# A change to a kernel

A Trainium2 kernel in Tile. Each change is traced through the code before it is run; then its result is given, and at the end why.

## The inputs

From the reference program:

~~~python
kernel_name = 'mk_adj_resnorm_d2_adj_768_a76b01'
~~~

The reference program's inputs, by name, type and shape:

~~~text
x: float32 [128, 64, 768]
adj: bool [128, 64, 64]
L0_gnn_W: float32 [12, 768, 64]
L0_gnn_b: float32 [64]
L0_gnn_w_src: float32 [12, 64, 1]
L0_gnn_w_dst: float32 [12, 64, 1]
L0_gnn_H_w: float32 [768, 768]
L0_gnn_H_b: float32 [768]
L1_gnn_Wq: float32 [768, 768]
L1_gnn_bq: float32 [768]
L1_gnn_Wk: float32 [768, 768]
L1_gnn_bk: float32 [768]
L1_gnn_Wv: float32 [768, 768]
L1_gnn_bv: float32 [768]
L1_gnn_Wf: float32 [768, 768]
L1_gnn_bf: float32 [768]
~~~

## The kernel

This version passes the check below.

~~~python
import math
from contextlib import ExitStack
import concourse.bass as bass
import concourse.tile as tile
from concourse import mybir
from concourse._compat import with_exitstack
from concourse.masks import make_identity
F32 = mybir.dt.float32
U8 = mybir.dt.uint8
AF = mybir.ActivationFunctionType
ALU = mybir.AluOpType
AX = mybir.AxisListType
PSUM = bass.MemoryType.PSUM
DRAM = bass.MemoryType.DRAM
P = 128
N = 64
D = 768
KC = D // P
KH = KC // 2
HALF = D // 2
H0, E0 = 12, 64
H1, E1 = 6, 128
BANK = 512
EP = E0 + 2
LEAKY = 0.2
EPS = 1e-5
NEG = -float(2**60)
X11, X12, X21, X22, S1, S2, S3, S4 = range(8)
W11, W21, W22, T1, T2, T3, N4 = range(7)
TURNS = (
    ("P1", 0, X11, W11),
    ("P6", 1, S2, T2),
    ("P2", 0, X12, W21),
    ("P7", 1, S3, T3),
    ("P5", 2, S1, T1),
    ("P4", 1, X22, N4),
    ("P3", 2, S4, W22),
)
class Beat:
    def __init__(self):
        self.lines = []
        self.soon = []
        self.due = None
    def start(self, line, after=0):
        self.lines.append([after, line])
    def product(self, emit, then):
        emit()
        self.tick()
        self.due = then
    def tick(self):
        due, self.due = self.due, None
        soon, self.soon = self.soon, []
        if due:
            due()
        for work in soon:
            work()
        for line in list(self.lines):
            if line[0] > 0:
                line[0] -= 1
                continue
            wait = next(line[1], None)
            if wait is None:
                self.lines.remove(line)
            else:
                line[0] = wait - 1
    def until(self, there):
        while not there():
            self.tick()
    def drain(self):
        while self.due or self.soon or self.lines:
            self.tick()
@with_exitstack
def two_layers(
    ctx: ExitStack,
    tc: tile.TileContext,
    x: bass.AP,
    xT: bass.AP,
    adj: bass.AP,
    w0: bass.AP,
    b0: bass.AP,
    w_src: bass.AP,
    w_dst: bass.AP,
    h_w: bass.AP,
    h_b: bass.AP,
    wq: bass.AP,
    bq: bass.AP,
    wk: bass.AP,
    bk: bass.AP,
    wv: bass.AP,
    bv: bass.AP,
    wf: bass.AP,
    bf: bass.AP,
    out: bass.AP,
):
    nc = tc.nc
    n_tiles = x.shape[0] // P
    n_quads = n_tiles // 4
    n_pairs = n_tiles // 2
    beat = Beat()
    const = ctx.enter_context(tc.tile_pool(name="const", bufs=1))
    wpool = ctx.enter_context(tc.tile_pool(name="weights", bufs=3))
    dram = ctx.enter_context(tc.tile_pool(name="dram", bufs=1, space=DRAM))
    dense = ctx.enter_context(tc.tile_pool(name="dense", bufs=4, space=PSUM))
    tiny = ctx.enter_context(tc.tile_pool(name="tiny", bufs=3))
    def sb(pool, shape, tag, name, bufs=None, dtype=F32):
        return pool.tile(shape, dtype, tag=tag, name=name, bufs=bufs)
    ident = const.tile([P, P], F32, name="ident")
    make_identity(nc, ident)
    power = const.tile([P, 1], F32, name="power")
    nc.vector.memset(power, -0.5)
    three = const.tile([P, 1], F32, name="three")
    nc.vector.memset(three, 3.0)
    bv_sb = const.tile([P, KC], F32, name="bv_sb")
    bq_sb = const.tile([P, H1], F32, name="bq_sb")
    bk_sb = const.tile([P, H1], F32, name="bk_sb")
    def prepared(w, name, queue, engine):
        t = sb(wpool, [P, 7, KH, HALF], "w", name)
        blocks = w.rearrange("(k c p) (m n) -> k m p c n", k=2, p=P, m=2)
        for at, k, m in ((W11, 0, 0), (W21, 1, 0), (W22, 1, 1), (T3, 0, 1)):
            queue.dma_start(t[:, at], blocks[k, m])
        yield t
        engine.tensor_tensor(t[:, T1], t[:, T3], t[:, W11], ALU.subtract)
        yield
        engine.tensor_tensor(t[:, T2], t[:, W22], t[:, T1], ALU.subtract)
        yield
        engine.tensor_tensor(t[:, T3], t[:, W22], t[:, T3], ALU.subtract)
        engine.tensor_tensor(t[:, N4], t[:, W21], t[:, T2], ALU.subtract)
    def at_once(steps):
        t = next(steps)
        for _ in steps:
            pass
        return t
    def heads(ap, n):
        return ap.rearrange("p (h e) -> p h e", h=n)
    def over_heads(ap, n):
        return ap.unsqueeze(1).to_broadcast([P, n, ap.shape[1]])
    def per_head(ap, k):
        return ap.unsqueeze(2).to_broadcast([P, ap.shape[1], k])
    def row(w, name, pool):
        t = pool.tile([P, w.shape[0]], F32, name=name)
        nc.sync.dma_start(t, w.partition_broadcast(P))
        return t
    def sums_of_tokens(engine, s, b11, b12, b21, b22):
        engine.tensor_tensor(s[:, 0], b21, b22, ALU.add)
        engine.tensor_tensor(s[:, 1], s[:, 0], b11, ALU.subtract)
        yield 1
        engine.tensor_tensor(s[:, 2], b11, b21, ALU.subtract)
        engine.tensor_tensor(s[:, 3], b12, s[:, 1], ALU.subtract)
    def by_token(name, blocks, w, reads):
        sums = [sb(dense, [P, BANK], "dense", f"{name}{i}") for i in range(3)]
        begun = set()
        for what, to, xb, wb in TURNS:
            ps = sums[to][:, 0:HALF]
            def emit():
                for c in range(KH):
                    nc.tensor.matmul(
                        ps,
                        lhsT=blocks[xb][:, c, :],
                        rhs=w[:, wb, c, :],
                        start=(c == 0 and to not in begun),
                        stop=(c == KH - 1),
                        skip_group_check=True,
                    )
            read = reads[what]
            beat.product(emit, lambda read=read, ps=ps: read(ps))
            begun.add(to)
    def variance_to_scale(y, eps, name):
        stats = tiny.tile([P, 2, nc.vector.BN_STATS_DIM], F32, tag="stats", name=f"st_{name}")
        for i in range(2):
            nc.vector.bn_stats(stats[:, i, :], y[:, i * HALF : (i + 1) * HALF])
        mv = tiny.tile([P, nc.vector.BN_AGGR_DIM], F32, tag="mv", name=f"mv_{name}")
        nc.vector.bn_aggr(mv, stats.rearrange("p a b -> p (a b)"))
        rs = tiny.tile([P, 2], F32, tag="rs", name=f"rs_{name}")
        nc.vector.tensor_scalar(rs[:, 0:1], mv[:, 1:2], eps, None, ALU.add)
        nc.vector.tensor_scalar(rs[:, 1:2], mv[:, 0:1], -1.0, None, ALU.mult)
        yield rs
        nc.gpsimd.tensor_tensor(rs[:, 0:1], rs[:, 0:1], power, ALU.pow)
        nc.gpsimd.tensor_tensor(rs[:, 1:2], rs[:, 1:2], rs[:, 0:1], ALU.mult)
    x1_there = [dram.tile([P, D], F32, name=f"x1_there_{t}") for t in range(n_tiles)]
    v_there = [dram.tile([P, D], F32, name=f"v_there_{t}") for t in range(n_tiles)]
    ops_there = [dram.tile([P, 2, 7 * KH, P], F32, name=f"ops_there_{q}") for q in range(n_quads)]
    def phase_a(pa, ps_a, dst_pool):
        w0_sb = at_once(prepared(w0, "w0_sb", nc.scalar, nc.vector))
        def load_xT(p):
            t = sb(pa, [P, KC, 2, P], "xT", f"xT_{p}", 1)
            nc.sync.dma_start(t, xT[:, p])
            return [t[:, 0:KH, 0], t[:, KH:KC, 0], t[:, 0:KH, 1], t[:, KH:KC, 1]]
        def x_blocks(p):
            b = load_xT(p)
            s = sb(pa, [P, 4, KH, P], "sx", f"sx_{p}", 1)
            yield 3
            yield from sums_of_tokens(nc.gpsimd, s, *b)
            blocks[p] = b + [s[:, i] for i in range(4)]
        blocks = {}
        beat.start(x_blocks(0))
        w_dst_sb = row(w_dst, "w_dst_sb", pa)
        w_src_sb = row(w_src, "w_src_sb", pa)
        b0_sb = row(b0, "b0_sb", pa)
        h_b_sb = row(h_b, "h_b_sb", pa)
        h_w_sb = at_once(prepared(h_w, "h_w_sb", nc.scalar, nc.gpsimd))
        nc.sync.dma_start(bv_sb, bv.rearrange("(c p) -> p c", p=P))
        nc.sync.dma_start(bq_sb, bq.rearrange("(c p) -> p c", p=P))
        nc.sync.dma_start(bk_sb, bk.rearrange("(c p) -> p c", p=P))
        wv_sb = at_once(prepared(wv, "wv_sb", nc.scalar, nc.gpsimd))
        step_b = pa.tile([P, HALF], F32, name="step_b")
        nc.gpsimd.tensor_tensor(step_b, h_b_sb[:, 0:HALF], h_b_sb[:, HALF:D], ALU.subtract)
        def tmp(name):
            return sb(pa, [P, D], "tmp", name, 8)
        def part(name):
            return sb(pa, [P, HALF], "part", name, 8)
        def tiles_of(p):
            return 4 * (p // 2) + p % 2, 4 * (p // 2) + p % 2 + 2
        def hidden(p, A, B):
            for S in (A, B):
                t = S["t"]
                S["h"] = sb(pa, [P, H0, EP], "h", f"h_{t}", 3)
                S["th"] = tmp(f"th_{t}")
                nc.gpsimd.memset(S["h"][:, :, E0 : E0 + 1], 1.0)
            u = {}
            def h_of(S, m):
                return S["h"][:, 6 * m : 6 * m + 6, 0:E0]
            def th_of(S, m):
                return heads(S["th"][:, m * HALF : (m + 1) * HALF], 6)
            def half_done(S, m):
                beat.soon.append(lambda: nc.scalar.activation(th_of(S, m), h_of(S, m), AF.Tanh))
            def p1(ps):
                u[1] = part(f"h1_{p}")
                nc.scalar.copy(u[1], ps)
            def p6(ps):
                u[2] = part(f"h2_{p}")
                nc.vector.tensor_tensor(u[2], u[1], ps, ALU.add)
            def p2(ps):
                nc.scalar.copy(h_of(A, 0), heads(ps, 6))
                nc.scalar.activation(th_of(A, 0), heads(ps, 6), AF.Tanh)
            def p7(ps):
                u[3] = part(f"h3_{p}")
                nc.vector.tensor_tensor(u[3], u[1], ps, ALU.add)
            def p5(ps):
                nc.vector.tensor_tensor(h_of(B, 1), heads(u[3], 6), heads(ps, 6), ALU.add)
                half_done(B, 1)
            def p4(ps):
                nc.vector.tensor_tensor(h_of(B, 0), heads(u[1], 6), heads(ps, 6), ALU.add)
                half_done(B, 0)
                beat.start(attend(B), 1)
            def p3(ps):
                nc.vector.tensor_tensor(h_of(A, 1), heads(u[2], 6), heads(ps, 6), ALU.add)
                half_done(A, 1)
                beat.start(attend(A), 1)
            by_token(f"h_{p}_", blocks[p], w0_sb, dict(P1=p1, P2=p2, P3=p3, P4=p4, P5=p5, P6=p6, P7=p7))
        def gate(p, A, B):
            for S in (A, B):
                t = S["t"]
                S["g"] = sb(pa, [P, D], "gate", f"g_{t}", 2)
                S["x"] = sb(pa, [P, D], "x", f"x_{t}", 2)
                nc.sync.dma_start(S["x"], x[t * P : (t + 1) * P, :])
            u = {}
            def g_of(S, m):
                return S["g"][:, m * HALF : (m + 1) * HALF]
            def done(S):
                g = S["g"]
                def steps():
                    nc.scalar.activation(g, g, AF.Tanh, scale=0.5)
                    yield 1
                    S["xg"] = tmp(f"xg_{S['t']}")
                    nc.scalar.activation(S["xg"], g, AF.Identity, bias=three, scale=-1.0)
                    yield 1
                    nc.gpsimd.tensor_tensor(S["xg"], S["xg"], S["x"], ALU.mult)
                beat.start(steps(), 0)
            def p1(ps):
                u[1] = part(f"g1_{p}")
                nc.vector.tensor_tensor(u[1], h_b_sb[:, HALF:D], ps, ALU.add)
                def more():
                    u[4] = part(f"g4_{p}")
                    nc.gpsimd.tensor_tensor(u[4], u[1], step_b, ALU.add)
                beat.soon.append(more)
            def p6(ps):
                u[2] = part(f"g2_{p}")
                nc.vector.tensor_tensor(u[2], u[1], ps, ALU.add)
            def p2(ps):
                nc.vector.tensor_tensor(g_of(A, 0), h_b_sb[:, 0:HALF], ps, ALU.add)
            def p7(ps):
                u[3] = part(f"g3_{p}")
                nc.vector.tensor_tensor(u[3], u[1], ps, ALU.add)
            def p5(ps):
                nc.vector.tensor_tensor(g_of(B, 1), u[3], ps, ALU.add)
            def p4(ps):
                nc.vector.tensor_tensor(g_of(B, 0), u[4], ps, ALU.add)
                done(B)
            def p3(ps):
                nc.vector.tensor_tensor(g_of(A, 1), u[2], ps, ALU.add)
                done(A)
            by_token(f"g_{p}_", blocks[p], h_w_sb, dict(P1=p1, P2=p2, P3=p3, P4=p4, P5=p5, P6=p6, P7=p7))
        def value(p):
            A, B = tiles_of(p)
            u = {}
            def kept(t, m, name):
                r = part(name)
                to = v_there[t][:, m * HALF : (m + 1) * HALF]
                beat.soon.append(lambda: nc.sync.dma_start(to, r))
                return r
            def p1(ps):
                u[1] = part(f"v1_{p}")
                nc.scalar.copy(u[1], ps)
            def p6(ps):
                u[2] = part(f"v2_{p}")
                nc.vector.tensor_tensor(u[2], u[1], ps, ALU.add)
            def p2(ps):
                nc.scalar.copy(kept(A, 0, f"v11_{p}"), ps)
            def p7(ps):
                u[3] = part(f"v3_{p}")
                nc.vector.tensor_tensor(u[3], u[1], ps, ALU.add)
            def p5(ps):
                nc.vector.tensor_tensor(kept(B, 1, f"v22_{p}"), u[3], ps, ALU.add)
            def p4(ps):
                nc.vector.tensor_tensor(kept(B, 0, f"v21_{p}"), u[1], ps, ALU.add)
            def p3(ps):
                nc.vector.tensor_tensor(kept(A, 1, f"v12_{p}"), u[2], ps, ALU.add)
            by_token(f"v_{p}_", x1_blocks.pop(p), wv_sb, dict(P1=p1, P2=p2, P3=p3, P4=p4, P5=p5, P6=p6, P7=p7))
        def attend(S):
            t, h, th = S["t"], S["h"], S["th"]
            bc = tmp(f"bc_{t}")
            nc.gpsimd.tensor_tensor(bc, th, w_dst_sb, ALU.mult)
            yield 1
            dst = tiny.tile([P, H0], F32, tag="dst", name=f"dst_{t}")
            nc.vector.tensor_reduce(dst, heads(bc, H0), AX.X, ALU.add)
            yield 1
            there = sb(dst_pool, [P, H0], "dst", f"there_{t}", 4)
            nc.sync.dma_start(there, dst)
            for b in range(2):
                rows = slice(b * N, (b + 1) * N)
                nc.sync.dma_start(
                    bc[rows, :],
                    there[rows, :].rearrange("j h -> (j h)").partition_broadcast(N),
                )
            nc.gpsimd.tensor_tensor(th, th, w_src_sb, ALU.mult)
            yield 2
            src = tiny.tile([P, H0], F32, tag="src", name=f"src_{t}")
            nc.vector.tensor_reduce(src, heads(th, H0), AX.X, ALU.add)
            yield 1
            d = tmp(f"d_{t}")
            dh = heads(d, H0)
            nc.gpsimd.tensor_tensor(
                dh, bc.rearrange("p (j h) -> p h j", h=H0), over_heads(S["bias"], H0), ALU.add
            )
            yield 1
            m = tiny.tile([P, H0], F32, tag="m0", name=f"m0_{t}")
            nc.vector.tensor_reduce(m, dh, AX.X, ALU.max)
            nc.vector.tensor_tensor(m, m, src, ALU.add)
            nc.vector.scalar_tensor_tensor(m, m, LEAKY, m, ALU.mult, ALU.max)
            up = tiny.tile([P, H0], F32, tag="up", name=f"up_{t}")
            nc.vector.tensor_tensor(up, src, m, ALU.subtract)
            low = tiny.tile([P, H0], F32, tag="low", name=f"low_{t}")
            nc.vector.scalar_tensor_tensor(low, src, LEAKY, m, ALU.mult, ALU.subtract)
            nc.gpsimd.tensor_tensor(
                h[:, :, 0:E0], h[:, :, 0:E0], over_heads(b0_sb, H0), ALU.add
            )
            yield 1
            e = tmp(f"e_{t}")
            nc.vector.scalar_tensor_tensor(heads(e, H0), dh, LEAKY, per_head(low, N), ALU.mult, ALU.add)
            nc.vector.tensor_tensor(dh, dh, per_head(up, N), ALU.add)
            yield 1
            nc.scalar.activation(e, e, AF.Exp)
            nc.scalar.activation(d, d, AF.Exp)
            hx = sb(pa, [P, 6, EP], "hx", f"hx_{t}", 2)
            hp = h.rearrange("p (c r) e -> p r c e", r=2)
            nc.sync.dma_start(hx[0:N, :, 0 : E0 + 1], hp[N:P, 0, :, 0 : E0 + 1])
            nc.sync.dma_start(hx[N:P, :, 0 : E0 + 1], hp[0:N, 1, :, 0 : E0 + 1])
            yield 1
            nc.vector.tensor_tensor(d, d, e, ALU.max)
            yield 1
            sT_ps = sb(ps_a, [P, 2 * BANK], "turned", f"sT_ps_{t}", 1)
            for c in range(KC):
                nc.tensor.transpose(sT_ps[:, c * P : (c + 1) * P], d[:, c * P : (c + 1) * P], ident)
            yield 1
            sT = tmp(f"sT_{t}")
            nc.scalar.copy(sT, sT_ps[:, 0:D])
            yield 1
            f_ps = sb(ps_a, [P, 2 * BANK], "f", f"f_ps_{t}", 1)
            for hd in range(H0):
                r = hd % 2
                at = r * BANK + hd // 2 * EP
                for b in range(2):
                    rows = slice(r * N, (r + 1) * N)
                    nc.tensor.matmul(
                        f_ps[b * N : (b + 1) * N, at : at + E0 + 1],
                        lhsT=sT[rows, hd // 2 * P + b * N : hd // 2 * P + (b + 1) * N],
                        rhs=(h[rows, hd, 0 : E0 + 1] if r == b else hx[rows, hd // 2, 0 : E0 + 1]),
                        start=True,
                        stop=True,
                    )
                if hd == 5:
                    yield 1
            yield 1
            f_ps = f_ps.rearrange("p (r n) -> p r n", r=2)[:, :, 0 : 6 * EP]
            f_ps = f_ps.rearrange("p r (c e) -> p r c e", c=6)
            r = tiny.tile([P, 2, 6, 1], F32, tag="r0", name=f"r0_{t}")
            nc.vector.reciprocal(r, f_ps[:, :, :, E0 : E0 + 1])
            f = sb(pa, [P, D], "y", f"f_{t}", 3)
            nc.vector.tensor_tensor(
                f.rearrange("p (c r e) -> p r c e", r=2, c=6),
                f_ps[:, :, :, 0:E0],
                r.to_broadcast([P, 2, 6, E0]),
                ALU.mult,
            )
            e = tmp(f"elu_{t}")
            nc.vector.tensor_scalar(e, f, 0.0, None, ALU.min)
            yield 1
            nc.scalar.activation(e, e, AF.Exp)
            yield 1
            nc.vector.scalar_tensor_tensor(f, e, -1.0, f, ALU.add, ALU.max)
            nc.vector.scalar_tensor_tensor(f, S["g"], 1.0, f, ALU.add, ALU.mult)
            nc.vector.tensor_tensor(f, f, S["xg"], ALU.add)
            yield 1
            scale = variance_to_scale(f, 4.0 * EPS, f"0_{t}")
            rs = next(scale)
            yield 1
            next(scale, None)
            yield 1
            nc.scalar.activation(f, f, AF.Identity, bias=rs[:, 1:2], scale=rs[:, 0:1])
            yield 1
            nc.sync.dma_start(x1_there[t], f)
            x1T_ps = sb(ps_a, [P, 2 * BANK], "turned", f"x1T_ps_{t}", 1)
            for c in range(KC):
                nc.tensor.transpose(x1T_ps[:, c * P : (c + 1) * P], f[:, c * P : (c + 1) * P], ident)
            yield 1
            p, side = S["p"], S["side"]
            if p not in x1_all:
                x1_all[p] = sb(pa, [P, 8, KH, P], "x1b", f"x1b_{p}", 1)
            xo = x1_all[p]
            nc.scalar.copy(
                xo[:, 2 * side : 2 * side + 2].rearrange("p k c t -> p (k c t)"), x1T_ps[:, 0:D]
            )
            turned[p] = turned.get(p, 0) + 1
            if turned[p] == 2:
                yield 1
                yield from sums_of_tokens(nc.gpsimd, xo[:, S1 : S4 + 1], *[xo[:, i] for i in range(4)])
                x1_blocks[p] = [xo[:, i] for i in range(8)]
                yield 1
                there = ops_there[p // 2][:, p % 2]
                nc.sync.dma_start(there[:, 0 : 2 * KH], xo[:, 0:2].rearrange("p k c t -> p (k c) t"))
                nc.sync.dma_start(there[:, 2 * KH : 7 * KH], xo[:, 3:8].rearrange("p k c t -> p (k c) t"))
        x1_all, x1_blocks, turned = {}, {}, {}
        def masks(p, A, B):
            a8 = sb(pa, [P, 2, N], "a8", f"a8_{p}", 2, U8)
            q, i = p // 2, p % 2
            nc.sync.dma_start(a8, adj[:, q, i : i + 3 : 2, :])
            bias = sb(pa, [P, 2, N], "bias", f"bias_{p}", 2)
            nc.vector.tensor_scalar(bias, a8, 1.0, -NEG, ALU.subtract, ALU.mult)
            A["bias"], B["bias"] = bias[:, 0, :], bias[:, 1, :]
        beat.drain()
        for p in range(n_pairs):
            ta, tb = tiles_of(p)
            A = {"t": ta, "p": p, "side": 0}
            B = {"t": tb, "p": p, "side": 1}
            masks(p, A, B)
            beat.until(lambda: p in blocks)
            hidden(p, A, B)
            gate(p, A, B)
            blocks.pop(p)
            if p + 1 < n_pairs:
                beat.start(x_blocks(p + 1), 1)
            if p:
                beat.until(lambda: p - 1 in x1_blocks)
                value(p - 1)
        beat.until(lambda: n_pairs - 1 in x1_blocks)
        value(n_pairs - 1)
        beat.drain()
    with (
        tc.tile_pool(name="pa", bufs=1) as pa,
        tc.tile_pool(name="ps_a", bufs=1, space=PSUM) as ps_a,
        tc.tile_pool(name="dst_there", bufs=1, space=DRAM) as dst_pool,
        tc.manual_schedule(),
    ):
        phase_a(pa, ps_a, dst_pool)
    def phase_b(pb, ps_b):
        wq_sb = at_once(prepared(wq, "wq_sb", nc.scalar, nc.vector))
        wk_sb = at_once(prepared(wk, "wk_sb", nc.scalar, nc.gpsimd))
        wf_sb = at_once(prepared(wf, "wf_sb", nc.scalar, nc.gpsimd))
        bf_sb = row(bf, "bf_sb", pb)
        def last_bias():
            for m, parts in enumerate((((0, W11), (1, W21)), ((0, W11), (0, T1), (1, W22)))):
                ps = sb(dense, [P, BANK], "dense", f"bias_ps_{m}")[:, 0:HALF]
                steps = [(k * KH + c, wb, c) for k, wb in parts for c in range(KH)]
                for i, (at, wb, c) in enumerate(steps):
                    nc.tensor.matmul(
                        ps,
                        lhsT=bv_sb[:, at : at + 1].to_broadcast([P, P]),
                        rhs=wf_sb[:, wb, c, :],
                        start=(i == 0),
                        stop=(i == len(steps) - 1),
                    )
                to = bf_sb[:, m * HALF : (m + 1) * HALF]
                nc.vector.tensor_tensor(to, to, ps, ALU.add)
        def part(name):
            return sb(pb, [P, HALF], "part", name, 8)
        def load(q):
            Q = {"q": q}
            ops = sb(pb, [P, 7 * KH, 2, P], "ops", f"ops_{q}", 1)
            for i in range(2):
                nc.sync.dma_start(ops[:, :, i, :], ops_there[q][:, i])
            b = [ops[:, k * KH : (k + 1) * KH].rearrange("p c i t -> p c (i t)") for k in range(7)]
            Q["blocks"] = b[0:2] + [None] + b[2:7]
            a8 = sb(pb, [P, 4, N], "a8", f"a8b_{q}", 2, U8)
            nc.sync.dma_start(a8, adj[:, q])
            bias = sb(pb, [P, 4, N], "bias", f"biasb_{q}", 2)
            nc.vector.tensor_scalar(bias, a8, 1.0, -NEG, ALU.subtract, ALU.mult)
            Q["bias"] = bias
            Q["v"] = []
            for i in range(4):
                v = sb(pb, [P, 2, HALF], "v", f"v_{q}_{i}", 4)
                there = v_there[4 * q + i].rearrange("(b j) n -> j b n", b=2)
                for r in range(2):
                    nc.sync.dma_start(v[r * N : (r + 1) * N], there[:, :, r * HALF : (r + 1) * HALF])
                Q["v"].append(v)
            Q["c"] = [sb(pb, [P, 2, KH, 2, P], "cT", f"cT_{q}_{i}", 3) for i in range(2)]
            return Q
        def by_feature(name, blocks, w, f, b_sb, r):
            sums = [sb(dense, [P, BANK], "dense", f"{name}{i}") for i in range(3)]
            begun = set()
            lo, hi = b_sb[:, f : f + 1], b_sb[:, f + 3 : f + 4]
            T = 2 * P
            u = {}
            def more(i, ps):
                u[i] = part(f"{name}u{i}")[:, 0:T]
                nc.vector.tensor_tensor(u[i], u[1], ps, ALU.add)
            def p1(ps):
                u[1] = part(f"{name}u1")[:, 0:T]
                nc.scalar.copy(u[1], ps)
            def p2(ps):
                nc.scalar.activation(r[:, 0, 0:T], ps, AF.Identity, bias=lo)
            def p5(ps):
                nc.vector.scalar_tensor_tensor(r[:, 1, T : 2 * T], ps, hi, u[3], ALU.add, ALU.add)
            def p4(ps):
                nc.vector.scalar_tensor_tensor(r[:, 0, T : 2 * T], ps, lo, u[1], ALU.add, ALU.add)
            def p3(ps):
                nc.vector.scalar_tensor_tensor(r[:, 1, 0:T], ps, hi, u[2], ALU.add, ALU.add)
            reads = dict(P1=p1, P2=p2, P3=p3, P4=p4, P5=p5, P6=lambda ps: more(2, ps), P7=lambda ps: more(3, ps))
            for what, to, xb, wb in TURNS:
                ps = sums[to][:, 0:T]
                def emit():
                    for c in range(KH):
                        nc.tensor.matmul(
                            ps,
                            lhsT=w[:, wb, c, f * P : (f + 1) * P],
                            rhs=blocks[xb][:, c, :],
                            start=(c == 0 and to not in begun),
                            stop=(c == KH - 1),
                            skip_group_check=True,
                        )
                read = reads[what]
                beat.product(emit, lambda read=read, ps=ps: read(ps))
                begun.add(to)
        def slab(Q, f, qT, kT):
            q = Q["q"]
            s_ps = sb(ps_b, [P, 4, 2, N], "s", f"s_ps_{q}_{f}", 1)
            for r in range(2):
                for i in range(4):
                    for b in range(2):
                        at = slice(i * P + b * N, i * P + (b + 1) * N)
                        nc.tensor.matmul(
                            s_ps[b * N : (b + 1) * N, i, r, :],
                            lhsT=qT[:, r, at],
                            rhs=kT[:, r, at],
                            start=True,
                            stop=True,
                        )
            yield 1
            s = sb(pb, [P, 4, 2, N], "s", f"s_{q}_{f}", 2)
            s3 = s.rearrange("p i r j -> p (i r) j")
            nc.vector.tensor_tensor(
                s, s_ps, Q["bias"].unsqueeze(2).to_broadcast([P, 4, 2, N]), ALU.add
            )
            m = tiny.tile([P, 8], F32, tag="m1", name=f"m1_{q}_{f}")
            nc.vector.tensor_reduce(m, s3, AX.X, ALU.max)
            yield 1
            nc.vector.tensor_tensor(s3, s3, per_head(m, N), ALU.subtract)
            yield 1
            nc.scalar.activation(s, s, AF.Exp, scale=1.0 / math.sqrt(E1))
            yield 1
            d = tiny.tile([P, 8], F32, tag="d1", name=f"d1_{q}_{f}")
            nc.vector.tensor_reduce(d, s3, AX.X, ALU.add)
            rd = tiny.tile([P, 8], F32, tag="r1", name=f"r1_{q}_{f}")
            nc.vector.reciprocal(rd, d)
            yield 1
            nc.vector.tensor_tensor(s3, s3, per_head(rd, N), ALU.mult)
            yield 1
            sT_ps = sb(ps_b, [P, 4, P], "turned", f"sT1_ps_{q}_{f}", 1)
            for i in range(4):
                nc.tensor.transpose(sT_ps[:, i, :], s[:, i].rearrange("p r j -> p (r j)"), ident)
            yield 1
            sT = sb(pb, [P, 4, P], "sT", f"sT1_{q}_{f}", 2)
            nc.scalar.copy(sT, sT_ps)
            yield 1
            c_ps = sb(ps_b, [P, 2, 4, P], "c", f"c_ps_{q}_{f}", 1)
            for i in range(4):
                for r in range(2):
                    rows = slice(r * N, (r + 1) * N)
                    for b in range(2):
                        nc.tensor.matmul(
                            c_ps[:, r, i, b * N : (b + 1) * N],
                            lhsT=Q["v"][i][rows, b, f * E1 : (f + 1) * E1],
                            rhs=sT[rows, i, b * N : (b + 1) * N],
                            start=True,
                            stop=True,
                        )
            yield 1
            for i in range(2):
                to = Q["c"][i][:, :, f]
                src = c_ps.rearrange("p r (k i) t -> p r i k t", i=2)[:, :, i]
                (nc.scalar.copy if i == 0 else nc.vector.tensor_copy)(to, src)
        def operands(Q, i):
            q, c = Q["q"], Q["c"][i]
            s = sb(pb, [P, 4, KH, P], "sc", f"sc_{q}_{i}", 2)
            b = [c[:, 0, :, 0], c[:, 1, :, 0], c[:, 0, :, 1], c[:, 1, :, 1]]
            yield from sums_of_tokens(nc.vector, s, *b)
            Q["ob", i] = b + [s[:, k] for k in range(4)]
        def rows_of(Q, i):
            q = Q["q"]
            for k in range(2):
                t = 4 * q + 2 * k + i
                y = sb(pb, [P, D], "y", f"y_{t}", 4)
                nc.sync.dma_start(y, x1_there[t])
                Q["y", i, k] = y
            yield 2
            for k in range(2):
                y = Q["y", i, k]
                nc.gpsimd.tensor_tensor(y, y, bf_sb, ALU.add)
                yield 1
        def output(Q, i):
            q = Q["q"]
            ya, yb = Q["y", i, 0], Q["y", i, 1]
            lo, hi = slice(0, HALF), slice(HALF, D)
            u = {}
            name = f"o_{q}_{i}_"
            def with_rows(k, of, y, m):
                def work():
                    u[k] = part(f"{name}{k}")
                    nc.gpsimd.tensor_tensor(u[k], u[of], y[:, m], ALU.add)
                beat.soon.append(work)
            def p1(ps):
                u[1] = part(f"{name}1")
                nc.scalar.copy(u[1], ps)
                with_rows(4, 1, yb, lo)
            def p6(ps):
                u[2] = part(f"{name}2")
                nc.vector.tensor_tensor(u[2], u[1], ps, ALU.add)
                with_rows(5, 2, ya, hi)
            def p2(ps):
                nc.vector.tensor_tensor(ya[:, lo], ya[:, lo], ps, ALU.add)
            def p7(ps):
                u[3] = part(f"{name}3")
                nc.vector.tensor_tensor(u[3], u[1], ps, ALU.add)
                nc.vector.tensor_tensor(u[3], u[3], yb[:, hi], ALU.add)
            def p5(ps):
                nc.vector.tensor_tensor(yb[:, hi], u[3], ps, ALU.add)
            def p4(ps):
                nc.vector.tensor_tensor(yb[:, lo], u[4], ps, ALU.add)
                beat.start(normed(yb, 4 * q + 2 + i), 0)
            def p3(ps):
                nc.vector.tensor_tensor(ya[:, hi], u[5], ps, ALU.add)
                beat.start(normed(ya, 4 * q + i), 0)
            by_token(name, Q["ob", i], wf_sb, dict(P1=p1, P2=p2, P3=p3, P4=p4, P5=p5, P6=p6, P7=p7))
        def normed(y, t):
            scale = variance_to_scale(y, EPS, f"1_{t}")
            rs = next(scale)
            yield 1
            next(scale, None)
            yield 1
            nc.scalar.activation(y, y, AF.Identity, bias=rs[:, 1:2], scale=rs[:, 0:1])
            yield 1
            nc.sync.dma_start(out[t * P : (t + 1) * P, :], y)
        Q = load(0)
        last_bias()
        before = None
        for q in range(n_quads):
            for f in range(3):
                qT = sb(pb, [P, 2, 4 * P], "qT", f"qT_{q}_{f}", 1)
                by_feature(f"q_{q}_{f}_", Q["blocks"], wq_sb, f, bq_sb, qT)
                kT = sb(pb, [P, 2, 4 * P], "kT", f"kT_{q}_{f}", 1)
                if f == 2 and before:
                    beat.start(rows_of(before, 1))
                    beat.start(operands(before, 1))
                by_feature(f"k_{q}_{f}_", Q["blocks"], wk_sb, f, bk_sb, kT)
                beat.start(slab(Q, f, qT, kT), 1)
            Q["blocks"] = None
            if before:
                beat.until(lambda: ("ob", 1) in before)
                output(before, 1)
            beat.start(rows_of(Q, 0))
            beat.until(lambda: not any(g.__name__ == "slab" for w, g in beat.lines))
            beat.start(operands(Q, 0))
            beat.until(lambda: ("ob", 0) in Q)
            nxt = load(q + 1) if q + 1 < n_quads else None
            output(Q, 0)
            before, Q = Q, nxt
        beat.start(rows_of(before, 1))
        beat.start(operands(before, 1))
        beat.until(lambda: ("ob", 1) in before)
        output(before, 1)
        beat.drain()
    with (
        tc.tile_pool(name="pb", bufs=1) as pb,
        tc.tile_pool(name="ps_b", bufs=1, space=PSUM) as ps_b,
        tc.manual_schedule(),
    ):
        phase_b(pb, ps_b)
def kernel(**inputs):
    import numpy as np
    import concourse.bacc as bacc
    from concourse.bass_utils import run_bass_kernel_spmd
    def of(name, shape=None):
        a = np.asarray(inputs[name])
        return a if shape is None else a.reshape(shape)
    tokens = 128 * 64
    quads = tokens // P // 4
    arrays = {
        "x": of("x", (tokens, D)),
        "xT": of("x", (quads, 2, 2, P, KC, P)).transpose(5, 0, 2, 4, 1, 3).reshape(P, 2 * quads, KC, 2, P),
        "adj": of("adj").reshape(quads, 4, P, N).transpose(2, 0, 1, 3),
        "w0": of("L0_gnn_W").transpose(1, 0, 2).reshape(D, D),
        "b0": of("L0_gnn_b"),
        "w_src": of("L0_gnn_w_src", (D,)),
        "w_dst": of("L0_gnn_w_dst", (D,)),
        "h_w": of("L0_gnn_H_w").T,
        "h_b": of("L0_gnn_H_b"),
        "wq": of("L1_gnn_Wq"),
        "bq": of("L1_gnn_bq"),
        "wk": of("L1_gnn_Wk"),
        "bk": of("L1_gnn_bk"),
        "wv": of("L1_gnn_Wv"),
        "bv": of("L1_gnn_bv"),
        "wf": of("L1_gnn_Wf"),
        "bf": of("L1_gnn_bf"),
    }
    arrays = {f"in_{k}": np.ascontiguousarray(v) for k, v in arrays.items()}
    nc = bacc.Bacc("TRN2", target_bir_lowering=False, num_devices=1)
    args = [
        nc.dram_tensor(k, v.shape, mybir.dt.from_np(v.dtype), kind="ExternalInput").ap()
        for k, v in arrays.items()
    ]
    args.append(nc.dram_tensor("out", (tokens, D), F32, kind="ExternalOutput").ap())
    with tile.TileContext(nc) as tc:
        two_layers(tc, *args)
    r = run_bass_kernel_spmd(nc, [arrays], core_ids=[0])
    return r.results[0]["out"].reshape(128, N, D)
~~~

## The check

Each version is built for the chip and then run in the instruction-level simulator with its race detector on. The run must end, and the outputs must be finite and agree with the reference within bounds. A version can fail by a data race, a semaphore race, a deadlock, NaN or inf, wrong values, a read of memory that it has not written, or a refusal by the build. The simulator fills memory that was never written with NaN and refuses most reads of bytes that still belong to an earlier tile. Tile gives a tile its slot at its first write; tiles of one tag take their slots in the order in which the code first writes them, while other ready work may be reordered; a deadlock over slots is found when the kernel is built. The race detector takes semaphore waits and drains, with what follows from them, as order. Queue order serves between TensorE's matmuls and transposes, except in the row-tile case below; on another engine it does not order a compute instruction's write after an earlier compute instruction's read, whatever the distance. It also counts as data races, when nothing orders them, two engines on one PSUM bank and 32-partition quadrant, reads included; two matmuls from different row tiles of one tiling mode into one bank and quadrant; and two Pool instructions in which different Q7 cores both read or both write the same 16 partitions, the cores being counted from each operand's start partition. A wait on an engine's compute instruction covers its earlier compute instructions. Most reads of SBUF or PSUM bytes last written under another tensor's name are refused, padding included.

## Change 1, to the kernel above

~~~diff
--- before.py
+++ after.py
@@ -27,6 +27,7 @@
 NEG = -float(2**60)
 X11, X12, X21, X22, S1, S2, S3, S4 = range(8)
 W11, W21, W22, T1, T2, T3, N4 = range(7)
+PLACES = {X11: 0, X12: 1, X22: 2, S1: 3, S2: 4, S3: 5, S4: 6}
 TURNS = (
     ("P1", 0, X11, W11),
     ("P6", 1, S2, T2),
@@ -120,9 +121,9 @@
             queue.dma_start(t[:, at], blocks[k, m])
         yield t
         engine.tensor_tensor(t[:, T1], t[:, T3], t[:, W11], ALU.subtract)
-        yield
+        yield 1
         engine.tensor_tensor(t[:, T2], t[:, W22], t[:, T1], ALU.subtract)
-        yield
+        yield 1
         engine.tensor_tensor(t[:, T3], t[:, W22], t[:, T3], ALU.subtract)
         engine.tensor_tensor(t[:, N4], t[:, W21], t[:, T2], ALU.subtract)
     def at_once(steps):
@@ -179,6 +180,7 @@
     x1_there = [dram.tile([P, D], F32, name=f"x1_there_{t}") for t in range(n_tiles)]
     v_there = [dram.tile([P, D], F32, name=f"v_there_{t}") for t in range(n_tiles)]
     ops_there = [dram.tile([P, 2, 7 * KH, P], F32, name=f"ops_there_{q}") for q in range(n_quads)]
+    ready = {}
     def phase_a(pa, ps_a, dst_pool):
         w0_sb = at_once(prepared(w0, "w0_sb", nc.scalar, nc.vector))
         def load_xT(p):
@@ -462,6 +464,9 @@
             if p:
                 beat.until(lambda: p - 1 in x1_blocks)
                 value(p - 1)
+        for name, w in (("wq_sb", wq), ("wk_sb", wk)):
+            ready[name] = prepared(w, name, nc.scalar, nc.gpsimd)
+            ready[name] = next(ready[name]), beat.start(ready[name], 6)
         beat.until(lambda: n_pairs - 1 in x1_blocks)
         value(n_pairs - 1)
         beat.drain()
@@ -473,8 +478,7 @@
     ):
         phase_a(pa, ps_a, dst_pool)
     def phase_b(pb, ps_b):
-        wq_sb = at_once(prepared(wq, "wq_sb", nc.scalar, nc.vector))
-        wk_sb = at_once(prepared(wk, "wk_sb", nc.scalar, nc.gpsimd))
+        wq_sb, wk_sb = ready["wq_sb"][0], ready["wk_sb"][0]
         wf_sb = at_once(prepared(wf, "wf_sb", nc.scalar, nc.gpsimd))
         bf_sb = row(bf, "bf_sb", pb)
         def last_bias():
@@ -493,13 +497,14 @@
                 nc.vector.tensor_tensor(to, to, ps, ALU.add)
         def part(name):
             return sb(pb, [P, HALF], "part", name, 8)
-        def load(q):
-            Q = {"q": q}
-            ops = sb(pb, [P, 7 * KH, 2, P], "ops", f"ops_{q}", 1)
+        def load_block(q, k):
+            t = sb(pb, [P, KH, 2, P], f"ops{k}", f"ops_{q}_{k}", 1)
+            at = PLACES[k] * KH
             for i in range(2):
-                nc.sync.dma_start(ops[:, :, i, :], ops_there[q][:, i])
-            b = [ops[:, k * KH : (k + 1) * KH].rearrange("p c i t -> p c (i t)") for k in range(7)]
-            Q["blocks"] = b[0:2] + [None] + b[2:7]
+                nc.sync.dma_start(t[:, :, i, :], ops_there[q][:, i, at : at + KH, :])
+            return t.rearrange("p c i t -> p c (i t)")
+        def load(Q):
+            q = Q["q"]
             a8 = sb(pb, [P, 4, N], "a8", f"a8b_{q}", 2, U8)
             nc.sync.dma_start(a8, adj[:, q])
             bias = sb(pb, [P, 4, N], "bias", f"biasb_{q}", 2)
@@ -512,9 +517,7 @@
                 for r in range(2):
                     nc.sync.dma_start(v[r * N : (r + 1) * N], there[:, :, r * HALF : (r + 1) * HALF])
                 Q["v"].append(v)
-            Q["c"] = [sb(pb, [P, 2, KH, 2, P], "cT", f"cT_{q}_{i}", 3) for i in range(2)]
-            return Q
-        def by_feature(name, blocks, w, f, b_sb, r):
+        def by_feature(name, blocks, w, f, b_sb, r, then=None):
             sums = [sb(dense, [P, BANK], "dense", f"{name}{i}") for i in range(3)]
             begun = set()
             lo, hi = b_sb[:, f : f + 1], b_sb[:, f + 3 : f + 4]
@@ -550,6 +553,8 @@
                 read = reads[what]
                 beat.product(emit, lambda read=read, ps=ps: read(ps))
                 begun.add(to)
+                if then:
+                    then(xb)
         def slab(Q, f, qT, kT):
             q = Q["q"]
             s_ps = sb(ps_b, [P, 4, 2, N], "s", f"s_ps_{q}_{f}", 1)
@@ -604,10 +609,14 @@
                             stop=True,
                         )
             yield 1
+            if f == 0:
+                Q["c"] = [sb(pb, [P, 2, KH, 2, P], "cT", f"cT_{q}_{i}", 3) for i in range(2)]
             for i in range(2):
                 to = Q["c"][i][:, :, f]
                 src = c_ps.rearrange("p r (k i) t -> p r i k t", i=2)[:, :, i]
                 (nc.scalar.copy if i == 0 else nc.vector.tensor_copy)(to, src)
+            if f == 2 and q + 1 < n_quads:
+                load(quads[q + 1])
         def operands(Q, i):
             q, c = Q["q"], Q["c"][i]
             s = sb(pb, [P, 4, KH, P], "sc", f"sc_{q}_{i}", 2)
@@ -669,34 +678,30 @@
             nc.scalar.activation(y, y, AF.Identity, bias=rs[:, 1:2], scale=rs[:, 0:1])
             yield 1
             nc.sync.dma_start(out[t * P : (t + 1) * P, :], y)
-        Q = load(0)
+        blocks = {xb: load_block(0, xb) for _, _, xb, _ in TURNS}
+        quads = {q: {"q": q} for q in range(n_quads)}
+        Q, before = quads[0], None
+        load(Q)
         last_bias()
-        before = None
-        for q in range(n_quads):
+        for q in range(n_quads + 1):
             for f in range(3):
-                qT = sb(pb, [P, 2, 4 * P], "qT", f"qT_{q}_{f}", 1)
-                by_feature(f"q_{q}_{f}_", Q["blocks"], wq_sb, f, bq_sb, qT)
-                kT = sb(pb, [P, 2, 4 * P], "kT", f"kT_{q}_{f}", 1)
-                if f == 2 and before:
-                    beat.start(rows_of(before, 1))
-                    beat.start(operands(before, 1))
-                by_feature(f"k_{q}_{f}_", Q["blocks"], wk_sb, f, bk_sb, kT)
-                beat.start(slab(Q, f, qT, kT), 1)
-            Q["blocks"] = None
-            if before:
-                beat.until(lambda: ("ob", 1) in before)
-                output(before, 1)
-            beat.start(rows_of(Q, 0))
-            beat.until(lambda: not any(g.__name__ == "slab" for w, g in beat.lines))
-            beat.start(operands(Q, 0))
-            beat.until(lambda: ("ob", 0) in Q)
-            nxt = load(q + 1) if q + 1 < n_quads else None
-            output(Q, 0)
-            before, Q = Q, nxt
-        beat.start(rows_of(before, 1))
-        beat.start(operands(before, 1))
-        beat.until(lambda: ("ob", 1) in before)
-        output(before, 1)
+                if q < n_quads:
+                    qT = sb(pb, [P, 2, 4 * P], "qT", f"qT_{q}_{f}", 1)
+                    by_feature(f"q_{q}_{f}_", blocks, wq_sb, f, bq_sb, qT)
+                if f < 2 and before:
+                    beat.start(operands(before, f))
+                    beat.start(rows_of(before, f))
+                if q < n_quads:
+                    kT = sb(pb, [P, 2, 4 * P], "kT", f"kT_{q}_{f}", 1)
+                    then = None
+                    if f == 2 and q + 1 < n_quads:
+                        then = lambda xb: blocks.update({xb: load_block(q + 1, xb)})
+                    by_feature(f"k_{q}_{f}_", blocks, wk_sb, f, bk_sb, kT, then)
+                    beat.start(slab(Q, f, qT, kT), 1)
+                if f < 2 and before:
+                    beat.until(lambda: ("ob", f) in before)
+                    output(before, f)
+            before, Q = Q, quads.get(q + 1)
         beat.drain()
     with (
         tc.tile_pool(name="pb", bufs=1) as pb,
~~~

### Trace

1. Hunks in the diff's order.
 - `PLACES`: maps block index to its position in `ops_there`.
 - `prepared`: bare `yield` becomes `yield 1`.
 - `ready = {}` is added. Phase A's tail now loads `wq_sb` and `wk_sb` (pool `weights`, tag `w`, bufs 3) with their Pool sums on the beat; phase B takes them from `ready`.
 - `load` splits into `load_block` (tags `ops0`, `ops1`, `ops3` to `ops7`, bufs 1 each) and `load(Q)` (a8, bias, v).
 - `by_feature` gains `then`.
 - `slab`: allocates `Q["c"]` at f = 0 and calls `load` for the next quad at f = 2.
 - Main loop: runs `n_quads + 1` trips; the wait on unfinished slabs goes; `operands(before, f)` starts between the q and k products.

2. Sizes. tokens = 8192, so n_tiles = 64, n_pairs = 32, n_quads = 16. Old `ops` was 21*2*128*4 = 21504 bytes per partition; the new tags are 7 times 3*2*128*4 = 3072, which is 21504. SBUF does not grow there.

3. Does `yield 1` work in both uses? `at_once` ignores the value. On the beat, `ready[name] = next(ready[name]), beat.start(ready[name], 6)` evaluates the right side while `ready[name]` is still the generator, so the tile comes out first and the remaining yields are 1, 1. A bare `yield` would have given None and removed the line. `beat.drain()` at the end of phase A finishes both lines, so T1, T2, T3 and N4 are written before phase B.

4. Do the `w` slots deadlock? First writes run w0, h_w, wv, wq, wk, wf. wq needs w0's slot, whose last readers are the matmuls of `hidden(31)`; wk needs h_w's, last read in `gate(31)`. Both are emitted in the loop before the new lines. wf needs wv's slot, and `value(31)` is emitted before phase B. Every slot dependency points backward.

5. Is `PLACES` right? Phase A stores `xo[:, 0:2]` at 0:6 and `xo[:, 3:8]` at 6:21, so X22 is at 2 and S1 to S4 at 3 to 6. That matches. The shapes agree: `t[:, :, i, :]` is [128, 3, 128], and so is the DRAM slice. TURNS names seven distinct blocks, each once, none of them X21.

6. Does `then` replace a block still to be read? It runs after `beat.product`, where `emit()` has already issued the three matmuls. At f = 2 the k product is the last reader of that block for quad q, and each block has one turn. The lambda's late `q` is called within the same trip, so q + 1 is correct.

7. Is `load(quads[q + 1])` early enough for the next slab, and late enough for v's old readers? This needs the beat counted. `product` gives one tick, so `by_feature` gives seven. `slab` starts with after = 1: tick 1 only lowers the count. Since `yield 1` stores 0, each later tick runs one part:
 - tick 2: score matmuls
 - tick 3: bias and max
 - tick 4: subtract
 - tick 5: Exp
 - tick 6: sum and reciprocal
 - tick 7: multiply
 - tick 8: transposes
 - tick 9: copy of sT
 - tick 10: `c_ps` matmuls
 - tick 11: copies into `Q["c"]`, then `load`
 
 Slab (q+1, 0) starts after 14 ticks and runs first at tick 16, so bias and v are there. Slabs 0 and 1 of q ended well before slab 2 did, so v's readers precede its replacement.

8. qT and kT, one slot each: the slab reads them at tick 2, and the next qT is first written by `p2`'s read at tick 4. Closed by that count.

9. Does `operands(before, 0)` start after the last slab wrote `Q["c"]`? The removed line was `beat.until(lambda: not any(g.__name__ == "slab" ...))`. Now take trip q = 0, f = 2: it ends with `beat.start(slab(Q, 2, qT, kT), 1)`, and `if f < 2 and before` is false. Trip q = 1, f = 0 runs `by_feature("q_1_0_", ...)`, ticks 1 to 7. Then `beat.start(operands(before, 0))` enters the list with after = 0. The first product of `k_1_0_` is tick 8: the slab issues its transposes, then `operands` runs its first part.

10. What does that part read? `c = Q["c"][0]` exists, allocated at slab f = 0. `b` is `c[:, 0, :, 0]`, ..., each [128, 3, 128] and spanning all three f. `s[:, 0] = b21 + b22` therefore reads the f = 2 slices of `cT_0_0`. Their only writer is `to = Q["c"][i][:, :, f]` with f = 2, at tick 11, three ticks later.

11. Could the scheduler put it right? Phase B runs under `tc.manual_schedule()`, and dependencies follow the traced order, so the read precedes the write and the copy becomes a later overwrite. The second part of `operands` runs at tick 9, also before tick 11, and sets `Q["ob", 0]`. Nothing reads the slices again for that half.

12. What do those bytes hold? `cT_0_0` is the first user of its slot in pool `pb`, and its f = 2 slices have no write under that name. They are either never written (NaN) or bytes of phase A's tiles in `pa`. Both are refused at the read, before any value reaches an output.

13. Remaining places. `operands(before, 1)` starts after further ticks, past tick 11, and is safe. On trip q = 16, `operands` starts with no q product before it, so slab 2 of quad 15 has not yet issued a part: the same fault, wider. There `rows_of` adds bf at ticks 3 and 4, while `with_rows` first reads `yb` at tick 5, so that order holds.

14. Weighing: the weight preload, block reload and slot order trace clean. The early read of `cT_0_0` follows from the fixed traced order, so it occurs on every schedule, first at quad 0. The forecast is a refused read of unwritten or foreign bytes in the Vector sum; NaN downstream would be only its consequence.

Verdict before the run: it reads memory that it has not written, or goes out of bounds (chance of passing: 3 in 100).

### Result

The version read memory that it had not written, or went out of bounds.

~~~text
RuntimeError: Attempt to read data for sbuf tensor cT_0_0_11558 (id: 2009) accessed memory that's potentially conflicting with
  - g_63_10935 (line 107, id: 1916)
  - v3_31_11283 (line 107, id: 1970)
~~~

## Trying a fix

Step 10 found it, and step 13 its twin on trip 16. In the message `cT_0_0` (id 2009) is the tile read; `g_63` (1916) and `v3_31` (1970) are the phase A tiles step 12 expected. `operands` must wait for slab 2's copies, however many ticks precede them.

~~~diff
--- before.py
+++ after.py
@@ -616,7 +616,10 @@
                 src = c_ps.rearrange("p r (k i) t -> p r i k t", i=2)[:, :, i]
                 (nc.scalar.copy if i == 0 else nc.vector.tensor_copy)(to, src)
+            Q["done"] = f
             if f == 2 and q + 1 < n_quads:
                 load(quads[q + 1])
         def operands(Q, i):
+            while Q.get("done") != 2:
+                yield 1
             q, c = Q["q"], Q["c"][i]
             s = sb(pb, [P, 4, KH, P], "sc", f"sc_{q}_{i}", 2)
~~~

At tick 11 the slab, earlier in the list, copies and sets the mark; `operands` then sums, and finishes at tick 12, before the k product's last tick, 14. Trip 16 polls through `until`. `cT_1_1` needs `cT_0_0`'s slot at tick 25, after `output` issued its last matmuls at tick 21. No bytes are added. The remaining risk is a fault behind the first, in the preload or block reload, which the failed run may not have exercised. Chance of passing: 90 in 100.

The patched version passed the check.

The pass confirms the cure: each half's sums now follow slab 2's copies, on trip 16 too. It does not prove the preload or block reload hunks, which no run tested alone, and the patched version was not run on a chip. What goes is the overlap of `operands` with the slab at ticks 8 and 9, where the inputs were still incomplete, and the early start on trip 16; `rows_of` still overlaps.

## Why change 1 failed

The rule is the check's: for most reads of SBUF or PSUM, this Vector sum's among them, bytes must be written under the reading tensor's name before they are read. `beat.until(lambda: not any(g.__name__ == "slab" for w, g in beat.lines))` gave that order before the change. A chip would be harmed: in the code's order the sums take leftover bytes and feed `output` (not run).

The trace in hindsight. Steps 9 and 10 decided it, and their tick counts hold.

Step 11, "Nothing reads the slices again for that half", is false: `Q["ob", i] = b + ...`, and TURNS uses X11, X12 and X22, so the matmuls of `output` read them later.

Step 13, "past tick 11, and is safe", is false on trip q = 16. There, in the failing version, `operands(before, 0)` takes ticks 1 and 2 and `output` 3 to 9, so `operands(before, 1)` first reads on tick 10, before the copies on tick 11.

The message settles step 12: the bytes belonged to phase A tiles.

To carry over. When a change removes a wait for generators stepped by a beat, count the ticks of the last writer against the first tick of the moved reader, on the first trip and on an added last trip where products are skipped.
